# State-space sequence mixer with gating, then expert-routed feed-forward and normalization

A Trainium2 kernel in raw Bass, and a series of changes to it. Each change is traced through the code, then its result is given.

Five engine programs run side by side in one block and are ordered only by semaphores. The first half convolves and gates 256 channels over 8 batches of 512 tokens, using tables of decays and Toeplitz rows in SBUF and the eight PSUM banks for products. The projected tokens are then normalized, given to one of 8 experts and counted in 8 quads of four 128-token tiles: PE counts into bank 6 or 7, the vector engine turns the counts into row numbers, and GpSimd stores each row of `X1` into `slots_dram` with an indirect DMA. SP loads the sorted rows back as 39 blocks, PE transposes and multiplies them with the expert weights, the vector engine normalizes, and GpSimd scatters the result to `out`. Rings of slots (`XS`, `F`, `WS`, `HT`) are reused under counts on semaphores such as `s_up` and `s_out`.

## The inputs

The reference program's inputs, by name, type and shape:

~~~text
L0_attn_hidden_states: float32 [8, 512, 128]
L0_attn_W_in: float32 [512, 128]
L0_attn_conv_w: float32 [256, 4]
L0_attn_conv_b: float32 [256]
L0_attn_log_dt: float32 [256]
L0_attn_log_A_real: float32 [256, 8]
L0_attn_A_imag: float32 [256, 8]
L0_attn_C_re: float32 [256, 8]
L0_attn_C_im: float32 [256, 8]
L0_attn_D: float32 [256]
L0_attn_W_out: float32 [128, 256]
L0_ffn_gate_w: float32 [8, 128]
L0_ffn_gate_b: float32 [8]
L0_ffn_expert_bias: float32 [8]
L0_ffn_w1: float32 [8, 128, 512]
L0_ffn_b1: float32 [8, 512]
L0_ffn_w2: float32 [8, 512, 128]
L0_ffn_b2: float32 [8, 128]
~~~

## The kernel

This version passes the check below. Parts that the changes do not touch are left out, as marked.

~~~python
import math
from contextlib import ExitStack
import numpy as np
import concourse.bass as bass
from concourse import mybir
F32 = mybir.dt.float32
I32 = mybir.dt.int32
U32 = mybir.dt.uint32
ALU = mybir.AluOpType
ACT = mybir.ActivationFunctionType
AX = mybir.AxisListType
P = 128
BATCH, SEQ, DM = 8, 512, 128
CHAN, STATES, TAPS = 256, 8, 4
EXPERTS, DFF = 8, 512
TOKENS = BATCH * SEQ
CHUNK = P
CHUNKS = SEQ // CHUNK
TILES = TOKENS // P
PAIRS = TILES // 2
GH = 8
STRIPS, STRIP = 4, 32
PAIR = GH // STRIPS
GROUPS = CHAN // GH
LAGS = CHUNKS - 1
SCOLS = LAGS * BATCH
KLEN = CHUNK + 1
KROW = 2 * CHUNK
BLOCKS = TILES + EXPERTS - 1
REGION = TOKENS + P
EMPTY_ROW = EXPERTS // 2 * REGION
SLOT_ROWS = EMPTY_ROW + P
FILL_ROWS = 7
FILL_TURNS = SLOT_ROWS // P // FILL_ROWS
FILLS = (5, 5, 5, 4)
KINDS = EXPERTS + 1
MANY = 1000.0
EARLY_QUADS = 5
EARLY_BLOCKS = 12
assert EARLY_BLOCKS <= 4 * EARLY_QUADS - (EXPERTS - 1) and EARLY_BLOCKS % 4 == 0
QUADS = TILES // 4
ROW = DM + 4
TOKEN_COL = DM
NO_TOKEN = 1 << 17
FCH = DFF // P
EPS = 1e-5
MAGIC = float(1.5 * 2 ** 23)
TWO_PI = 6.2831850
QUARTER = float(math.pi / 2)
TURN = float(1.0 / (2.0 * math.pi))
T_SLOTS = 8
LAG_ORDER = (3, 1, 2)
X_BANKS, Z_BANKS = (4, 5, 0, 1), (2, 3, 6, 7)
LEAD = 3
A_BATCH = 4
XPAD = TAPS - 1
FIRST = 2 * GH
EARLY = 14
UP_BANKS, SLOT_BANKS, DOWN_BANKS = (0, 1, 4, 5), (2, 3), (6, 7)
AHEAD = 2
HT_LEAD, F1_LEAD = 3, 2
ROWS_RING, OUT_RING, STAGE_RING, DEEP = 12, 8, 4, 4
X1_RING = 8
assert EARLY_BLOCKS == ROWS_RING and BLOCKS == 3 * ROWS_RING + 3
def wait_past(engine, semaphore, count):
    if not isinstance(count, int) or count > 0:
        engine.wait_ge(semaphore, count)
def wait_apart(engine, semaphore, count):
    if not isinstance(count, int) or count > 0:
        engine.wait_ge(semaphore, count)
        engine.nop(nofuse=True)
def build(nc, hidden_t, w_in_t, conv_w, conv_b, states, d_skip, w_out, gate_w_t,
          gate_b, expert_bias, w1, b1, w2, b2, out):
    kext = nc.dram_tensor("kernel_rows", [CHAN, KROW], F32).ap()
    rows_dram = nc.dram_tensor("decay_and_turns", [2, P * GROUPS], F32).ap()
    toeplitz = bass.AP(kext.tensor, 0, [[1, P], [KROW, CHAN], [1, CHUNK]])
    slots_dram = nc.dram_tensor("dispatched_rows", [SLOT_ROWS, ROW], F32).ap()
    out_rows = out.rearrange("b l d -> (b l) d")
    ctx = ExitStack()
    with ctx:
        def sb(name, shape, dt=F32):
            return ctx.enter_context(nc.sbuf_tensor(name, shape, dt))
        def sem(name):
            return ctx.enter_context(nc.semaphore(name))
        banks = ctx.enter_context(nc.psum_tensor("banks", [P, 8 * 512], F32))
        bank = [banks[:, i * 512:(i + 1) * 512] for i in range(8)]
        def backwards(i, at, count):
            return bass.AP(banks[:, :].tensor, i * 512 + at, [[8 * 512, P], [CHUNK, count], [-1, CHUNK]])
        X = sb("X", [P, CHAN, TILES])
        Z = sb("Z", [P, CHAN, TILES])
        BR = sb("BR", [P, 3 * 4096])
        CR = sb("CR", [P, GROUPS * KLEN])
        TR = sb("TR", [P, T_SLOTS * GH * CHUNK])
        RE = sb("RE", [P, 4096 + 3840])
        RW, EN = RE[:, 0:4096], RE[:, 4096:]
# ... lines 96 to 101 left out
        decay_row = RW[:, 0:2048]
        turns_row = RW[:, 2048:4096]
        decay = RE[:, 0:3 * 2048].rearrange("p (m c) -> p m c", m=LAGS)
        XT = sb("XT", [P, A_BATCH, XPAD + SEQ])
# ... lines 106 to 108 left out
        BC = Wx[:, :, :].rearrange("p t c -> p (t c)").rearrange("p (k m c) -> p k m c", k=2, m=4)
        V = Win[:, 0:2 * GH * SCOLS].rearrange("p (k h c) -> p k h c", k=2, h=GH)
# ... lines 111 to 116 left out
        quarter = sb("quarter", [P, 1])
        tau = sb("tau", [P, LAGS])
        jrow = EN[:, 2976:2976 + KLEN]
        phase = sb("phase", [P, 1])
        epscol = sb("epscol", [P, 1])
        mask16 = sb("mask16", [P, 2 * GH])
        mask8 = sb("mask8", [P, GH])
        Kx = TR[:, 4096:4096 + 2 * KROW].rearrange("p (j c) -> p j c", j=2)
        dskip = sb("dskip", [P, 2])
        ident = sb("ident", [P, P])
        LATE = 2048 + 384
        before = Win[:, 2 * GH * SCOLS:]
        ones = EN[:, 2048:2176]
        w_out_d = cbias[:, :]
        centre = sb("centre", [P, DM + EXPERTS])
        Wo = Wx[:, :, :].rearrange("p t c -> p (t c)")[:, 0:2 * (DM + EXPERTS)].rearrange("p (j c) -> p j c", j=2)
        gwT = sb("gwT", [P, EXPERTS])
        gbias = sb("gbias", [P, 3, EXPERTS])
        XG = EN[:, 2816:3328].rearrange("p (k h t) -> p k h t", k=2, h=GH)
        YT = EN[:, 3328:3840].rearrange("p (k c) -> p k c", k=2)
        GT = RW[:, 0:2048].rearrange("p (s k c) -> p s k c", s=2, k=4)
        square = RW[:, 2048:2048 + DM]
        empty_block = RW[:, 2304:2304 + ROW]
        empty_at = RW[:, 2440:2441].bitcast(U32)
        X1 = TR[:, 0:4 * X1_RING * ROW].rearrange("p (s k c) -> p s k c", s=X1_RING, k=4)
        x1_tokens = TR[:, 0:4 * X1_RING * ROW].rearrange("p (t c) -> p t c", c=ROW)
        ssq = sb("ssq", [P, 2, 4])
        sd = sb("sd", [P, 2, 4])
        rs = sb("rs", [P, 2, 4])
        LG = EN[:, 3712:3744].rearrange("p (k e) -> p k e", k=4)
        first = EN[:, 3744:3776].rearrange("p (k e) -> p k e", k=4)
        top = EN[:, 3776:3784].rearrange("p (i k) -> p i k", i=2)
        def late(at, shape, dt=F32):
            view = CR[:, LATE + 768 + at:LATE + 768 + at + shape]
            return view if dt == F32 else view.bitcast(dt)
        pos = late(216, 4 * X1_RING, U32).rearrange("p (s k) -> p s k", s=X1_RING)
        posf = late(44, 4)
        ebase = EN[:, 2176:2184]
        free_row = EN[:, 2184:2192]
        brow = EN[:, 2200:2200 + BLOCKS + 1]
        row_steps = EN[:, 2240:2240 + (BLOCKS + 1) * KINDS].rearrange("p (b e) -> p b e", e=KINDS)
        back = EN[:, 2608:2608 + KINDS]
        base = EN[:, 2624:2624 + KINDS]
        bexpf = late(136, BLOCKS + 1)
        bexp = late(176, BLOCKS + 1, I32)
        cnt = late(400, 6 * KINDS).rearrange("p (i e) -> p i e", e=KINDS)
        erow = EN[:, 2192:2200]
        bstart = late(264, BLOCKS + 1)
        first_row = late(304, BLOCKS + 1, I32)
        OH = EN[:, 0:80].rearrange("p (s e k) -> p s e k", s=2, e=EXPERTS)
# ... lines 167 to 176 left out
        XS = rows_home[:, 0:ROWS_RING * ROW].rearrange("p (s c) -> p s c", s=ROWS_RING)
        F = rows_home[:, 2048:2048 + OUT_RING * DM].rearrange("p (s c) -> p s c", s=OUT_RING)
        stage_home = Z[:, :, :].rearrange("p t c -> p (t c)")
        WS = stage_home[:, 0:STAGE_RING * DFF].rearrange("p (s c) -> p s c", s=STAGE_RING)
        HT = stage_home[:, 2048:2048 + DEEP * DFF].rearrange("p (s c) -> p s c", s=DEEP)
# ... lines 182 to 238 left out
        s_zs = sem("gates_ready")
        s_z = sem("z_ready")
        s_bt = sem("state_turns_ready")
        s_bw = sem("state_turns_step")
        s_bs = sem("state_sines_ready")
        s_be = sem("state_decay_ready")
        s_t = [sem(f"toeplitz_loaded{k}") for k in range(T_SLOTS)]
        s_bc = sem("group_tables_ready")
        s_s = sem("states_summed")
        s_v = sem("states_ready")
        s_y = sem("group_done")
        s_yc = sem("mixer_output_copied")
        s_tp = sem("gated_transposed")
        s_gt = sem("gated_t_copied")
        s_o = sem("mixer_projected")
        s_sq = sem("squares_summed")
        s_sqrt = sem("root_table_loaded")
        s_sd = sem("deviation_ready")
        s_rs = sem("scale_ready")
        s_x1 = sem("x1_ready")
        s_lg = sem("logits_ready")
        s_top = sem("maxima_ready")
        s_empty = sem("empty_rows_ready")
        s_fill = sem("slots_emptied")
        s_last = sem("last_empty_rows_ready")
        s_empties = sem("last_empty_rows_stored")
        s_pl = sem("places_step")
        s_oh = sem("one_hot_ready")
        s_upto = sem("one_hot_summed")
        s_cp = sem("counts_ready")
        s_pos = sem("positions_ready")
        s_be2 = sem("block_experts_ready")
        s_first = sem("block_rows_ready")
        s_sc = [sem(f"rows_dispatched{k}") for k in range(X1_RING)]
        s_rconst = sem("dispatch_constants_ready")
        s_cconst = sem("counting_constants_ready")
        s_oc = sem("one_hot_constants_ready")
        s_ew = sem("expert_weights_loaded")
        s_xs = [sem(f"slots_loaded{k}") for k in range(ROWS_RING)]
        s_ep = sem("slots_transposed")
        s_ext = sem("slots_t_copied")
        s_up = sem("hidden_summed")
        s_ws = [sem(f"first_weights_staged{k}") for k in range(STAGE_RING)]
        s_b1 = sem("first_biases_loaded")
        s_ht = sem("hidden_ready")
        s_dn = sem("expert_out_summed")
        s_f1 = sem("residual_added_to_block")
        s_f2 = sem("expert_bias_added")
        s_f3 = sem("expert_stats_ready")
        s_f4 = sem("expert_moments_ready")
        s_f5 = sem("expert_deviations_ready")
        s_f6 = sem("expert_scale_ready")
        s_f7 = sem("normalized_ready")
        s_out = [sem(f"out_stored{k}") for k in range(OUT_RING)]
        LOG_DT, LOG_A, A_IM, C_RE, C_IM = range(5)
        (DT, EA, AR, AI, TURNS, TH, EM1, ER, CM1, WR, WI, T1, T2, PP, QQ, AXX, AYY, MX, RAT, PHI, AMP, DEN, T3,
         T4) = range(24)
        def block_of(step, behind):
            n = step - behind
            return n if 0 <= n < BLOCKS else None
        def table_values(engine, which, n, last):
            return nc.values_load_multi_w_load_instructions(
                which[0:1, n:n + 4] if isinstance(n, int) else which[0:1, bass.ds(n, 4)], engines=[engine.engine], min_val=0, max_val=last,
                skip_runtime_bounds_check_because="the table is counted on the chip and clamped to its range")[1]
        def projected(slot, k):
            at = (k % 2) * (DM + EXPERTS)
            return bank[2 + slot * 2 + k // 2][:, at:at + DM + EXPERTS]
        def all_projected(slot, first_col, cols):
            pair = banks[:, (2 + slot * 2) * 512:(4 + slot * 2) * 512].rearrange("p (b c) -> p b c", b=2)
            return pair[:, :, 0:2 * (DM + EXPERTS)].rearrange("p b (k c) -> p b k c", k=2)[:, :, :, first_col:first_col + cols]
        def quad_of(step, behind):
            n = step - behind
            if not 0 <= n < QUADS:
                return None
            return n, n % 2, (n + A_BATCH) % BATCH
        def stage_weights(queue, n, e):
            wait_past(queue, s_up, n - (STAGE_RING - 1))
            queue.dma_start(WS[:, n % STAGE_RING, :], w1.rearrange("e d f -> (e d) f")[bass.ds(e * P, P), :])\
                 .then_inc(s_ws[n % STAGE_RING], 16)
        def load_batch(queue, b):
            slot = b % A_BATCH
            queue.dma_start(XT[:, slot, XPAD:], hidden_t[:, b, :]).then_inc(s_xt[slot], 16)
        block = ctx.enter_context(nc.Block(no_gpsimd_drain=True))
        @block.sync
        def _(sp):
# ... lines 324 to 344 left out
            for b in range(A_BATCH, BATCH):
                turns = FILLS[b - A_BATCH]
                sp.wait_ge(s_a, (b - A_BATCH) * 2 + 2)
                load_batch(sp, b)
                sp.dma_start(rows_of[:, filled:filled + turns, :],
# ... lines 350 to 355 left out
            def load_toeplitz(r, k):
                group = r * T_SLOTS + k
                if not isinstance(r, int):
                    sp.wait_ge(s_tm, group - (T_SLOTS - 1))
                sp.dma_start(Tring[:, k, :, :], toeplitz[:, bass.ds(group * GH, GH), :]).then_inc(s_t[k], 16)
            for k in range(T_SLOTS):
                load_toeplitz(0, k)
# ... lines 363 to 375 left out
            def load_slots(n, row):
                slot, turn = n % ROWS_RING, n // ROWS_RING
                if turn:
                    old = n - ROWS_RING
                    sp.wait_ge(s_out[old % OUT_RING], (old // OUT_RING + 1) * 16)
                sp.dma_start(XS[:, slot, :], slots_dram[bass.ds(row, P), :]).then_inc(s_xs[slot], 16)
            sp.wait_ge(s_be2, 1)
            experts = table_values(sp, bexp, 0, EXPERTS - 1)
# ... lines 384 to 386 left out
            rows = table_values(sp, first_row, 0, last_row)
            sp.wait_ge(s_tp, QUADS * 4)
            for n in range(EARLY_QUADS):
                sp.wait_ge(s_sc[(n + A_BATCH) % BATCH], 64)
            for n in range(4):
                load_slots(n, rows[n])
            for g in range(4, BLOCKS, 4):
                if g == EARLY_BLOCKS:
                    sp.wait_ge(s_be2, 2)
                    sp.wait_ge(s_first, 2)
                    for n in range(EARLY_QUADS, QUADS):
                        sp.wait_ge(s_sc[(n + A_BATCH) % BATCH], 64)
                rows = table_values(sp, first_row, g, last_row)
                experts = table_values(sp, bexp, g, EXPERTS - 1)
# ... lines 401 to 403 left out
            for k in range(OUT_RING):
                sp.wait_ge(s_out[k], 16 * ((BLOCKS - 1 - k) // OUT_RING + 1))
        @block.gpsimd
        def _(pool):
# ... lines 408 to 414 left out
            nc.gpsimd.memset(empties, 0.0).then_inc(s_pstep, 1)
            pool.wait_ge(s_pstep, 2)
            nc.gpsimd.memset(empties.rearrange("p (n c) -> p n c", c=ROW)[:, :, TOKEN_COL].bitcast(U32), NO_TOKEN)\
              .then_inc(s_empty, 1)
            nc.gpsimd.affine_select(out=mask16[:, :], in_=mask16[:, :], compare_op=ALU.is_ge, fill=0.0, base=0,
                                    pattern=[[-STRIP // 2, 2], [-STRIP, STRIPS], [-STATES, PAIR]], channel_multiplier=1).then_inc(s_pstep, 1)
            pool.wait_ge(s_pstep, 3)
            nc.gpsimd.affine_select(out=mask16[:, :], in_=mask16[:, :], compare_op=ALU.is_ge, fill=0.0, base=STATES - 1,
                                    pattern=[[STRIP // 2, 2], [STRIP, STRIPS], [STATES, PAIR]], channel_multiplier=-1).then_inc(s_pstep, 1)
            pool.wait_ge(s_pstep, 4)
            nc.gpsimd.tensor_tensor(mask8[:, :], mask16[:, 0:GH], mask16[:, GH:2 * GH], ALU.add).then_inc(s_const, 1)
            nc.gpsimd.memset(Sel, 0.0).then_inc(s_sel0, 1)
# ... lines 427 to 429 left out
            nc.gpsimd.memset(quarter[:, :], QUARTER).then_inc(s_pstep, 1)
            pool.wait_ge(s_pstep, 5)
            nc.gpsimd.affine_select(out=ident[:, :], in_=ident[:, :], compare_op=ALU.is_equal, fill=0.0, base=0,
                                    pattern=[[-1, P]], channel_multiplier=1).then_inc(s_const, 1)
            def group_tables(r, k):
                g = r * 2 + k
                wait_apart(pool, s_s, g - 1)
                one = bass.ds(g, 1)
                falls = decay.rearrange("p m (s n g) -> p (m s) n g", s=STRIPS, g=GROUPS)[:, :, :, one].rearrange("p m n g -> p m (n g)")
                nc.gpsimd.tensor_tensor(
                    BC[:, k, 0:LAGS, :].rearrange("p m (s r n) -> p (m s) r n", s=STRIPS, r=2),
                    Btab[:, :, :, :, :, one].rearrange("p m s r n g -> p (m s) r (n g)"),
                    falls.unsqueeze(2).to_broadcast([P, LAGS * STRIPS, 2, PAIR * STATES]), ALU.mult).then_inc(s_bc, 1)
            pool.wait_ge(s_c, 2)
            nc.gpsimd.memset(ones, 1.0)
            nc.gpsimd.iota(erow, [[-1, EXPERTS]], base=EXPERTS, channel_multiplier=0, allow_small_or_imprecise_dtypes=True)
            def up_or_down(view, first_up, step_up, first_down, step_down):
                pairs = view.rearrange("p (q r) -> p r q", r=2)
                for r, at, step in ((0, first_up, step_up), (1, first_down, step_down)):
                    nc.gpsimd.iota(pairs[:, r, :], [[step, EXPERTS // 2]], base=at, channel_multiplier=0,
                                   allow_small_or_imprecise_dtypes=True)
            up_or_down(ebase, 0, REGION, 1 - REGION, -REGION)
            up_or_down(free_row, 0, REGION, 1 - REGION, -REGION)
            up_or_down(base[:, 0:EXPERTS], 0, REGION, REGION - P, REGION)
            up_or_down(back[:, 0:EXPERTS], -P, 0, P, 0)
            nc.gpsimd.memset(base[:, EXPERTS:], float(EMPTY_ROW))
            nc.gpsimd.memset(back[:, EXPERTS:], 0.0)
            nc.gpsimd.memset(row_steps[:, :, EXPERTS:], 0.0)
            for r, step in ((0, P), (1, -P)):
                nc.gpsimd.iota(row_steps[:, :, 0:EXPERTS].rearrange("p b (q r) -> p r b q", r=2)[:, r, :, :],
                               [[step, BLOCKS + 1], [0, EXPERTS // 2]], base=0, channel_multiplier=0,
                               allow_small_or_imprecise_dtypes=True)
            nc.gpsimd.iota(brow, [[1, BLOCKS + 1]], base=0, channel_multiplier=0, allow_small_or_imprecise_dtypes=True)
            pool.wait_ge(s_a, PAIRS)
            pool.wait_ge(s_bs, LAGS * 2)
            pool.wait_ge(s_be, LAGS)
            for k in range(2):
                group_tables(0, k)
            with pool.Fori(1, GROUPS // 2) as r:
                for k in range(2):
                    group_tables(r, k)
            def dispatch(s):
                at = quad_of(s, 0)
                if at:
                    n, slot, batch = at
                    wait_apart(pool, s_pos, n + 1)
                    wait_apart(pool, s_x1, n + 1)
                    if n == 0:
                        pool.wait_ge(s_rconst, 1)
                    for k in range(4):
                        pool.indirect_dma_start(slots_dram, bass.IndirectOffsetOnAxis(pos[:, batch, k:k + 1], 0),
                                                X1[:, batch, k, :], None).then_inc(s_sc[batch], 16)
            nc.gpsimd.memset(before, 0.0).then_inc(s_cconst, 1)
            pool.wait_ge(s_cconst, 1)
            nc.gpsimd.affine_select(out=before, in_=before, compare_op=ALU.is_gt, fill=-1.0, base=0, pattern=[[1, P]],
                                    channel_multiplier=-1).then_inc(s_cconst, 1)
            pool.wait_ge(s_yc, GROUPS + LEAD)
            nc.gpsimd.memset(OH[:, :, :, 4], 0.0)
            nc.gpsimd.memset(carry, 1.0).then_inc(s_oc, 1)
            pool.wait_ge(s_oc, 1)
            nc.gpsimd.memset(carry.rearrange("p (e k) -> p e k", e=EXPERTS)[:, :, 0], 0.0).then_inc(s_oc, 1)
            nc.gpsimd.memset(cnt[:, 5, EXPERTS:], 0.0)
            nc.gpsimd.memset(cnt[:, 1, EXPERTS:], MANY)
            nc.gpsimd.memset(x1_tokens[:, :, TOKEN_COL + 1:], 0.0)
            nc.gpsimd.iota(x1_tokens[:, :, TOKEN_COL].bitcast(U32), [[P, TILES]], base=0, channel_multiplier=1)\
              .then_inc(s_rconst, 1)
            nc.gpsimd.iota(empty_at, [[0, 1]], base=EMPTY_ROW, channel_multiplier=1)
            nc.gpsimd.memset(empty_block, 0.0).then_inc(s_last, 1)
            pool.wait_ge(s_last, 1)
            nc.gpsimd.memset(empty_block[:, TOKEN_COL:TOKEN_COL + 1].bitcast(U32), NO_TOKEN).then_inc(s_last, 1)
            pool.wait_ge(s_last, 2)
            pool.wait_ge(s_fill, 16 * len(FILLS))
            pool.indirect_dma_start(slots_dram, bass.IndirectOffsetOnAxis(empty_at, 0), empty_block, None)\
                .then_inc(s_empties, 16)
            for s in range(QUADS):
                dispatch(s)
            pool.wait_ge(s_empties, 16)
            for n in range(BLOCKS):
                slot = n % OUT_RING
                wait_apart(pool, s_f7, n + 1)
                pool.indirect_dma_start(
                    out_rows, bass.IndirectOffsetOnAxis(XS[:, n % ROWS_RING, TOKEN_COL:TOKEN_COL + 1].bitcast(U32), 0),
                    F[:, slot, :], None, bounds_check=TOKENS - 1, oob_is_err=False).then_inc(s_out[slot], 16)
        @block.scalar
        def _(act):
            act.dma_start(Win[:, :], w_in_t).then_inc(s_win, 16)
            for b in range(2):
                load_batch(act, b)
            act.wait_ge(s_params, 16)
            nc.scalar.activation(sm[:, DT, :], prm[:, LOG_DT, :], ACT.Exp).then_inc(s_yt, LEAD)
            nc.scalar.activation(sm[:, EA, :], prm[:, LOG_A, :], ACT.Exp).then_inc(s_exp1, 1)
            act.wait_ge(s_dec, 1)
            nc.scalar.activation(sm[:, TH, :], sm[:, AR, :], ACT.Tanh, scale=0.5).then_inc(s_tanh, 1)
            act.wait_ge(s_ang, 1)
            nc.scalar.activation(smt[:, :, :], smt[:, :, :], ACT.Sin, scale=TWO_PI).then_inc(s_sin1, 1)
            def c_decay(groups):
                for g in groups:
                    last = nc.scalar.activation(Ctab[:, g, :], jrow[:, :], ACT.Exp, scale=sm[:, AR, g:g + 1])
                last.then_inc(s_ce, 1)
            act.wait_ge(s_pad, 2)
            c_decay(range(EARLY))
            act.wait_ge(s_rat, 1)
            nc.scalar.activation(sm[:, PHI, :], sm[:, RAT, :], ACT.Arctan).then_inc(s_atan, 1)
            nc.scalar.activation(sm[:, T4, :], sm[:, T3, :], ACT.Sqrt).then_inc(s_hyp, 1)
            def keep_z(i, k):
                n = i * 4 + k
                if n == PAIRS - 1:
                    act.wait_ge(s_zlast, 1)
                else:
                    act.wait_ge(s_a, n + 1)
                nc.scalar.activation(z_pairs[:, :, k % 2, :, bass.ds(i * 2 + k // 2, 1)].rearrange("p c j b -> p j (c b)"),
                                     bank[Z_BANKS[k]][:, :].rearrange("p (j c) -> p j c", j=2), ACT.Copy).then_inc(s_z, 1)
            def state_sines(i):
                for q, scale, bias in ((1, TWO_PI, 0.0), (0, -TWO_PI, quarter[:, :])):
                    rows = Btab[:, LAG_ORDER[i] - 1, :, q, :, :].rearrange("p s n g -> p s (n g)")
                    act.wait_ge(s_bt, i * 2 + 2)
                    nc.scalar.activation(rows, rows, ACT.Sin, scale=scale, bias=bias).then_inc(s_bs, 1)
            def state_decay(lag):
                nc.scalar.activation(decay[:, lag, :], decay_row, ACT.Exp, scale=tau[:, lag:lag + 1]).then_inc(s_be, 1)
            def c_sines(half):
                part = turnsC[:, half * 16:half * 16 + 16, :].rearrange("p g j -> p (g j)")
                act.wait_ge(s_ct, half + 1)
                nc.scalar.activation(part, part, ACT.Sin, scale=TWO_PI).then_inc(s_cs, 1)
            def c_turns(half):
                act.wait_ge(s_phi, 1)
                for g in range(half * 16, half * 16 + 16):
                    last = nc.scalar.activation(turnsC[:, g, :], jrow[:, :], ACT.Identity, scale=sm[:, TURNS, g:g + 1],
                                                bias=sm[:, PHI, g:g + 1])
                last.then_inc(s_cl, 1)
# ... lines 559 to 589 left out
            def group_input(r, k):
                g = r * 2 + k
                wait_past(act, s_s, g - 1)
                nc.scalar.activation(XG[:, k, :, :], X[:, bass.ds(g * GH, GH), :], ACT.Silu).then_inc(s_xg, 1)
            def group_product(r, k):
                g = r * 2 + k
# ... lines 596 to 608 left out
            def gate_silu(r):
                part = Z[:, bass.ds(r * 2 * GH, 2 * GH), :].rearrange("p c t -> p (c t)")
                nc.scalar.activation(part, part, ACT.Silu).then_inc(s_zs, 1)
            def groups_and_gate(r):
                for k in range(2):
                    group_product(r, k)
                    group_input(r + 1, k)
                gate_silu(r + 1)
# ... lines 617 to 657 left out
            def copy_slots(t, j):
                n = t * DEEP + j
                act.wait_ge(s_ep, n + 1)
                wait_past(act, s_up, n - (DEEP - 1))
                nc.scalar.activation(XsT[:, j % DEEP, :], bank[SLOT_BANKS[j % 2]][:, 0:P], ACT.Copy).then_inc(s_ext, 1)
            def expert_deviations(t, j, part):
                act.wait_ge(s_f4, t * DEEP + (j + 1))
                nc.scalar.activation(esd[:, part], emv[:, part, 1], ACT.Sqrt, bias=epscol[:, :]).then_inc(s_f5, 1)
# ... lines 666 to 697 left out
        def _(dve):
            steps = [0]
            def done(instruction):
                steps[0] += 1
                instruction.then_inc(s_vstep, 1)
                dve.wait_ge(s_vstep, steps[0])
# ... lines 704 to 724 left out
            def bias(i, k):
                n = i * 4 + k
                dve.wait_ge(s_a, n + 1)
                b = bass.ds(i * 2 + k // 2, 1)
                tt(x_pairs[:, :, k % 2, :, b].rearrange("p c j b -> p j (c b)"),
                   bank[X_BANKS[k]][:, :].rearrange("p (j c) -> p j c", j=2),
                   cbias[:, :].unsqueeze(1).to_broadcast([P, 2, CHAN]), ALU.add).then_inc(s_xb, 1)
            def state_turns(i, step):
                lag = tau[:, LAG_ORDER[i] - 1:LAG_ORDER[i]]
                for half in range(2):
# ... lines 735 to 741 left out
                    elif step == 1:
                        ts(cosine, cosine, MAGIC, None, ALU.subtract).then_inc(s_bw, 1)
                    elif step == 2:
                        stt(sine, row, lag, cosine, ALU.mult, ALU.subtract).then_inc(s_bw, 1)
# ... lines 746 to 781 left out
            done(tt(v(T1), v(RAT), v(RAT), ALU.mult))
            ts(v(T3), v(T1), 1.0, None, ALU.add).then_inc(s_rat, 1)
            dve.wait_ge(s_rat, 1)
            done(tt(v(T1), v(EA), v(EA), ALU.mult))
# ... lines 786 to 792 left out
            def reflect(condition, about):
                done(ts(v(T2), v(PHI), -2.0, about, ALU.mult, ALU.add))
                done(tt(v(T2), v(T2), v(T1), ALU.mult))
                done(tt(v(PHI), v(PHI), v(T2), ALU.add))
# ... lines 797 to 802 left out
            dve.wait_ge(s_const, 1)
            ts(v(PHI), v(PHI), phase[:, :], None, ALU.add).then_inc(s_phi, 1)
            dve.wait_ge(s_hyp, 1)
            done(tt(v(AMP), v(T4), v(DEN), ALU.mult))
# ... lines 807 to 810 left out
            def c_fraction(half):
                dve.wait_ge(s_cl, half + 1)
                wait_past(dve, s_ct, half)
                part, whole = turnsC[:, half * 16:half * 16 + 16, :], wholeC
                done(ts(whole, part, MAGIC, MAGIC, ALU.add, ALU.subtract))
                tt(part, part, whole, ALU.subtract).then_inc(s_ct, 1)
            def c_table(half):
                part = slice(half * 16, half * 16 + 16)
                dve.wait_ge(s_ce, 2)
                dve.wait_ge(s_cs, half + 1)
                tt(Ctab[:, part, :], Ctab[:, part, :], turnsC[:, part, :], ALU.mult).then_inc(s_c, 1)
# ... lines 822 to 876 left out
            def output(r, k):
                g = r * 2 + k
                group = X[:, bass.ds(g * GH, GH), :].rearrange("p h t -> p (h t)")
                gates = Z[:, bass.ds(g * GH, GH), :].rearrange("p h t -> p (h t)")
                dve.wait_ge(s_zs, r + 1)
                dve.wait_ge(s_y, g + 2)
                tt(group, bank[4 + k][:, 0:GH * TILES], gates, ALU.mult).then_inc(s_yc, 1)
            dve.wait_ge(s_a, PAIRS)
            dve.wait_ge(s_const, 3)
            dve.wait_ge(s_late, 64)
            ts(centre[:, 0:DM], ident[:, :], 1.0 / DM, None, ALU.subtract).then_inc(s_ctr, 1)
            tt(gbias[:, 2, :], gbias[:, 0, :], gbias[:, 1, :], ALU.add).then_inc(s_ctr, 1)
            states(0, 0)
# ... lines 890 to 902 left out
            def scale(s):
                at = quad_of(s, 1)
                if at:
                    n, slot, batch = at
                    dve.wait_ge(s_sd, n + 1)
                    nc.vector.reciprocal(rs[:, slot, :], sd[:, slot, :]).then_inc(s_rs, 1)
            def each_expert(a):
                return a.unsqueeze(2).to_broadcast([P, 4, EXPERTS])
            def hot(slot):
                return OH[:, slot, :, 0:4].rearrange("p e k -> p k e")
# ... lines 913 to 936 left out
            def normalize_quad(s):
                at = quad_of(s, 1)
                if at:
                    n, slot, batch = at
                    tt(X1[:, batch, :, 0:DM].rearrange("p (b k) c -> p b k c", b=2), all_projected(slot, 0, DM),
                       rs[:, slot, :].rearrange("p (b k) -> p b k", b=2).unsqueeze(3).to_broadcast([P, 2, 2, DM]),
                       ALU.mult).then_inc(s_x1, 1)
            def places(s):
                at = quad_of(s, 2)
                if at:
# ... lines 947 to 956 left out
                    dve.wait_ge(s_pl, n * 4 + 4)
                    stt(pos[:, batch, :], posf, -1.0, posf, ALU.mult, ALU.max).then_inc(s_pos, 1)
            c = lambda i: cnt[:, i, :]
            blocks, taken = c(1)[:, 0:EXPERTS], c(5)[:, 0:EXPERTS]
            def kinds_of(at, end):
                count = end - at
                shape = [P, count, KINDS]
                return (count, lambda a: a.unsqueeze(1).to_broadcast(shape), brow[:, 0:count].unsqueeze(2).to_broadcast(shape),
                        passed[:, 0:count, :], begun[:, 0:count, :], block_rows[:, 0:count, :])
# ... lines 966 to 975 left out
            def experts_of_blocks(at, end):
# ... lines 977 to 980 left out
                done(nc.vector.tensor_reduce(bexpf[:, 0:count], over, AX.X, ALU.add))
                ts(bexp[:, at:end], bexpf[:, 0:count], EXPERTS - 1.0, None, ALU.min).then_inc(s_be2, 2 if at else 1)
                if at:
                    done(tt(c(4), c(3), c(5), ALU.subtract))
            def rows_of_kinds(at, end):
                count, each_kind, each_block, over, under, rows = kinds_of(at, end)
                tt(c(4), c(4) if at else c(3), back, ALU.mult)
                done(tt(under, under, over, ALU.subtract))
                done(tt(c(4), c(4), base, ALU.add))
            def rows_of_blocks(at, end):
                count, each_kind, each_block, over, under, rows = kinds_of(at, end)
                done(tt(rows, row_steps[:, 0:count, :], each_kind(c(4)), ALU.add))
                done(tt(rows, rows, under, ALU.mult))
                done(nc.vector.tensor_reduce(bstart[:, 0:count], rows, AX.X, ALU.add))
                nc.vector.tensor_copy(first_row[:, at:end], bstart[:, 0:count]).then_inc(s_first, 1)
                dve.wait_ge(s_first, 2 if at else 1)
            dve.wait_ge(s_yc, GROUPS + LEAD)
            dve.wait_ge(s_cconst, 2)
            dve.wait_ge(s_oc, 2)
            dve.wait_ge(s_rconst, 1)
            nc.vector.memset(rs[:, 0, :], 1.0).then_inc(s_f1, F1_LEAD)
            dve.wait_ge(s_f1, F1_LEAD)
# ... lines 1003 to 1018 left out
            def residual(n):
                slot = n % OUT_RING
                dve.wait_ge(s_dn, n + 1)
                wait_past(dve, s_out[slot], n // OUT_RING * 16)
                tt(F[:, slot, :], bank[DOWN_BANKS[n % 2]][:, 0:P], XS[:, n % ROWS_RING, 0:DM], ALU.add).then_inc(s_f1, 1)
            def scales_of(n):
                last = min(n + 1, BLOCKS - 1)
                part = slice(n % DEEP, last % DEEP + 1)
                dve.wait_ge(s_f5, n // 2 + 1)
                nc.vector.reciprocal(ers[:, part], esd[:, part]).then_inc(s_f6, 1)
            def second_bias(n, e):
                slot = n % OUT_RING
                dve.wait_ge(s_f1, n + (F1_LEAD + 1))
                tt(F[:, slot, :], F[:, slot, :], B2[:, bass.ds(e, 1), :].rearrange("p e d -> p (e d)"), ALU.add)\
                  .then_inc(s_f2, 1)
            def normalize(n):
                slot, deep = n % OUT_RING, n % DEEP
                dve.wait_ge(s_f6, n // 2 + 1)
                ts(F[:, slot, :], F[:, slot, :], emv[:, deep, 0:1], ers[:, deep:deep + 1], ALU.subtract, ALU.mult)\
                  .then_inc(s_f7, 1)
            def moments(n):
                slot, deep = n % OUT_RING, n % DEEP
                dve.wait_ge(s_f2, n + 1)
                nc.vector.bn_stats(est[:, deep, :], F[:, slot, :]).then_inc(s_f3, 1)
                wait_apart(dve, s_f3, n + 1)
                nc.vector.bn_aggr(emv[:, deep, :], est[:, deep, :]).then_inc(s_f4, 1)
# ... lines 1045 to 1069 left out
        def _(pe):
            mm = nc.tensor.matmul
            def project(i, k):
                n = i * 4 + k
                batch = i * 2 + k // 2
                slot = batch % A_BATCH
                pe.wait_ge(s_xt[slot], (batch // A_BATCH + 1) * 16)
                wait_past(pe, s_xb, n - 3)
                wait_past(pe, s_z, n - 3)
                if i == 3 and k >= 2:
                    pe.wait_ge(s_kx, k - 1)
                def project_x(j):
                    chunk = k % 2 * 2 + j
                    for tap in range(TAPS):
                        at = chunk * CHUNK + tap
                        last = mm(bank[X_BANKS[k]][:, j * CHAN:(j + 1) * CHAN], XT[:, slot, at:at + CHUNK], Wx[:, tap, :],
                                  start=(tap == 0), stop=(tap == TAPS - 1))
                    return last
                def project_z(j):
                    at = XPAD + (k % 2 * 2 + j) * CHUNK
                    return mm(bank[Z_BANKS[k]][:, j * CHAN:(j + 1) * CHAN], XT[:, slot, at:at + CHUNK], Win[:, CHAN:],
                              start=True, stop=True)
# ... lines 1092 to 1148 left out
            def finish(r, k):
# ... lines 1150 to 1158 left out
                mm(y[:, 0:GH * TILES].rearrange("p (h t) -> p h t", h=GH)[:, :, BATCH:], BC[:, slot, LAGS, :],
                   V[:, slot, :, :], start=False, stop=True).then_inc(s_y, 1)
            pe.wait_ge(s_xb, PAIRS - 1)
            pe.wait_ge(s_z, PAIRS - 1)
# ... lines 1163 to 1192 left out
            def output_projection(s):
                at = quad_of(s, 1)
                if at:
                    n, slot, batch = at
                    wait_past(pe, s_x1, n - 1)
                    wait_past(pe, s_sq, (n - 1) * 4)
                    pe.wait_ge(s_wox, 1)
                    pe.wait_ge(s_xt[batch % A_BATCH], 32 + 16 * (batch < A_BATCH))
                    for k in range(4):
                        pe.wait_ge(s_gt, n * 2 + (k // 2 + 1 if n else 2))
                        at = XPAD + k * CHUNK
                        mm(projected(slot, k), XT[:, batch % A_BATCH, at:at + CHUNK], centre[:, :], start=True, stop=False)
# ... lines 1205 to 1207 left out
                        last.then_inc(s_o, 1)
            def count(s):
                at = quad_of(s, 2)
                if at:
                    n, slot, batch = at
                    pe.wait_ge(s_oh, n + 1)
                    pe.wait_ge(s_oc, 2)
                    wait_past(pe, s_pl, (n - 1) * 4)
                    counted = bank[6 + slot][:, 0:40]
                    mm(counted, before[:, :], OH[:, slot, :, :].rearrange("p e k -> p (e k)"), start=True, stop=False)
                    pe.wait_ge(s_upto, n + 1)
                    mm(counted, ones[:, :], upto[:, slot, :], start=False, stop=True).then_inc(s_cp, 1)
            pe.wait_ge(s_cconst, 2)
            for s in range(QUADS + 1):
                if s != 1:
                    transpose_gated(s)
                if s == 2:
                    count(s)
                output_projection(s)
                if s == 1:
                    transpose_gated(s)
                if s != 2:
                    count(s)
            def transpose_slots(r, m):
                n, slot = r * ROWS_RING + m, m % ROWS_RING
                pe.wait_ge(s_xs[slot], (r + (m // ROWS_RING + 1)) * 16)
                wait_past(pe, s_ext, n - 1)
                nc.tensor.transpose(bank[SLOT_BANKS[m % 2]][:, 0:P], XS[:, slot, 0:DM], ident[:, :]).then_inc(s_ep, 1)
            def up(r, m):
                n, stage = r * ROWS_RING + m, m % STAGE_RING
                pe.wait_ge(s_ws[stage], (r * (ROWS_RING // STAGE_RING) + (m // STAGE_RING + 1)) * 16)
                pe.wait_ge(s_ext, n + 1)
                wait_past(pe, s_ht, n + (HT_LEAD - 3))
                for c in range(FCH):
                    last = mm(bank[UP_BANKS[m % 4]][:, c * P:c * P + P], WS[:, stage, c * P:c * P + P], XsT[:, m % DEEP, :],
                              start=True, stop=True)
                last.then_inc(s_up, 1)
            def down(r, m, experts):
                n = r * ROWS_RING + m
                pe.wait_ge(s_ht, n + (HT_LEAD + 1))
                pe.wait_ge(s_f1, n + (F1_LEAD - 1))
                e = bass.ds(experts[m % 4], 1)
                for c in range(FCH):
                    last = mm(bank[DOWN_BANKS[m % 2]][:, 0:P], HT[:, m % DEEP, c * P:c * P + P],
                              W2[:, e, c * DM:(c + 1) * DM].rearrange("p e d -> p (e d)"),
                              start=(c == 0), stop=(c == FCH - 1))
                last.then_inc(s_dn, 1)
            pe.wait_ge(s_sq, (QUADS - 1) * 4)
            pe.wait_ge(s_x1, QUADS - 1)
            count(QUADS + 1)
            transpose_slots(0, 0)
            transpose_slots(0, 1)
            up(0, 0)
            pe.wait_ge(s_ew, 32)
            pe.wait_ge(s_be2, 1)
            pe.wait_ge(s_sq, QUADS * 4)
            pe.wait_ge(s_x1, QUADS)
            transpose_slots(0, 2)
            up(0, 1)
            pe.wait_ge(s_pl, QUADS * 4)
            with pe.Fori(0, BLOCKS // ROWS_RING) as r:
                pe.wait_ge(s_be2, r + 1)
                for m in range(ROWS_RING):
                    transpose_slots(r, m + 3)
                    up(r, m + 2)
                    if m % 4 == 0:
                        experts = table_values(pe, bexp, r * ROWS_RING + m, EXPERTS - 1)
                    down(r, m, experts)
            tail = BLOCKS // ROWS_RING
            up(tail, 2)
            experts = table_values(pe, bexp, BLOCKS - 3, EXPERTS - 1)
            for m in range(3):
                down(tail, m, experts)
_ORDER = ("hidden_t", "w_in_t", "conv_w", "conv_b", "states", "d_skip",
          "w_out", "gate_w_t", "gate_b", "expert_bias", "w1", "b1", "w2", "b2")
def kernel(**inputs):
    import numpy as _np
    import concourse.bacc as _bacc
# ... lines 1286 to 1288 left out
    def by_group(x):
        return x.reshape((GH, GROUPS) + x.shape[1:]).swapaxes(0, 1).reshape(x.shape)
    def by_state(x):
        x = x.reshape(STRIPS, PAIR, GROUPS, STATES).transpose(0, 1, 3, 2).reshape(STRIPS, 1, PAIR * STATES, GROUPS)
        return _np.concatenate([x, x], axis=1).reshape(P, GROUPS)
# ... lines 1294 to 1315 left out
    for name in _ORDER:
        x = _np.ascontiguousarray(laid[name])
        arrays[name] = x
        args.append(nc.dram_tensor(name, x.shape, _mybir.dt.from_np(x.dtype), kind="ExternalInput").ap())
    args.append(nc.dram_tensor("out", (BATCH, SEQ, DM), F32, kind="ExternalOutput").ap())
# ... lines 1321 to 1324 left out
~~~

## The check

Each version is built for the chip and then run in the instruction-level simulator with its race detector on. The run must end, and the outputs must be finite and agree with the reference within bounds. A version can fail by a data race (a PSUM bank conflict among them), a semaphore race, a deadlock, NaN or inf, wrong values, a read of memory that it has not written, or a refusal by the build. The simulator fills memory that was never written with NaN and refuses most reads of bytes that still belong to an earlier tile.

## Change 1, to the kernel above

~~~diff
--- before.py
+++ after.py
@@ -138,6 +138,7 @@
         square = RW[:, 2048:2048 + DM]
         empty_block = RW[:, 2304:2304 + ROW]
         empty_at = RW[:, 2440:2441].bitcast(U32)
+        pause = RW[:, 2560:3072]
         X1 = TR[:, 0:4 * X1_RING * ROW].rearrange("p (s k c) -> p s k c", s=X1_RING, k=4)
         x1_tokens = TR[:, 0:4 * X1_RING * ROW].rearrange("p (t c) -> p t c", c=ROW)
         ssq = sb("ssq", [P, 2, 4])
@@ -260,6 +261,7 @@
         s_top = sem("maxima_ready")
         s_empty = sem("empty_rows_ready")
         s_fill = sem("slots_emptied")
+        s_pause = sem("pause_over")
         s_last = sem("last_empty_rows_ready")
         s_empties = sem("last_empty_rows_stored")
         s_pl = sem("places_step")
@@ -477,6 +479,8 @@
                     if n == 0:
                         pool.wait_ge(s_rconst, 1)
                     for k in range(4):
+                        nc.gpsimd.memset(pause, 0.0).then_inc(s_pause, 1)
+                        pool.wait_ge(s_pause, n * 4 + k + 1)
                         pool.indirect_dma_start(slots_dram, bass.IndirectOffsetOnAxis(pos[:, batch, k:k + 1], 0),
                                                 X1[:, batch, k, :], None).then_inc(s_sc[batch], 16)
             nc.gpsimd.memset(before, 0.0).then_inc(s_cconst, 1)
~~~

The change adds a 512-column view `pause` of `RW` and a semaphore `s_pause`, and puts a GpSimd `memset` of that view and a wait on `s_pause` before each row store in `dispatch`. Two things are to be checked: whether columns 2560 to 3071 of `RW` hold no live data of another buffer while `dispatch` runs, and whether each wait's count `n * 4 + k + 1` equals the memsets issued so far.

`pause` is elements 2560 to 3071 of `RE`, inside the second lag of `decay`, 2048:4096, which earlier held `turns_row`. ACT's `state_decay` writes `decay`, and Pool waits for all three lags with `pool.wait_ge(s_be, LAGS)`. The reader is `group_tables`, issued on Pool ahead of `dispatch`. By the Trainium skill's page "GPSIMD Engine Reference", each core serves the same 16 partitions of every instruction and starts the next when its share is done, so the memset cannot overtake those reads. The late cuts of `RW` in the printed lines are `GT` 0:2048, `square` 2048:2176, `empty_block` 2304:2436 and `empty_at` 2440. `pause` begins past all four.

Each pass of `for k in range(4)` issues one memset that adds 1 to `s_pause`. `dispatch` takes n from 0 to 7 in order, so 4n + k + 1 memsets stand before each wait: 1 at the first, 32 at the last. The wait needs only Pool's own memset, so it ends, and the store still follows `s_pos` and `s_x1`.

Verdict: it passes the check.

Result: the version passed the check.

## Change 2, to the kernel above

~~~diff
--- before.py
+++ after.py
@@ -1254,10 +1254,13 @@
                 last.then_inc(s_dn, 1)
             pe.wait_ge(s_sq, (QUADS - 1) * 4)
             pe.wait_ge(s_x1, QUADS - 1)
-            count(QUADS + 1)
             transpose_slots(0, 0)
             transpose_slots(0, 1)
             up(0, 0)
+            count(QUADS)
+            transpose_slots(0, 2)
+            up(0, 1)
+            count(QUADS + 1)
             pe.wait_ge(s_ew, 32)
             pe.wait_ge(s_be2, 1)
             pe.wait_ge(s_sq, QUADS * 4)
~~~

The change places `count(QUADS + 1)` after `up(0, 0)` and adds calls of `count(QUADS)`, `transpose_slots(0, 2)` and `up(0, 1)` before it. Two things are to be checked: whether `s_cp`, `s_ep` and `s_up` each get exactly the increments that their waiters count on, and whether the slots these transposes and products wait for can arrive before `count(QUADS + 1)` has run.

`count` ends with a product that adds 1 to `s_cp`. The loop `for s in range(QUADS + 1)` already calls it for s = 2 to 8, which `quad_of(s, 2)` turns into quads 0 to 6. The added `count(QUADS)` is n = 6 again, so `s_cp` reaches 9 for eight quads. `transpose_slots(0, 2)` and `up(0, 1)` also remain further down, which gives `s_ep` and `s_up` one increment too many. The first slots wait on SP for `s_be2` 1, `s_tp` 32 and `s_sc` of quads 0 to 4, printed waits, none of them on quad 7's `count`.

The repeated call breaks first. Its slot is 6 % 2 = 0, so it writes `bank[6]`, where `places` reads quad 6's counts after the first call. The guard `wait_past(pe, s_pl, (n - 1) * 4)` asks for 20, the steps of quads 0 to 4; quad 6 takes `s_pl` from 24 to 28. `s_oh` and `s_x1` at 7 count other instructions. PE can write the bank during the vector engine's read, a collision that the Trainium skill's page "PSUM — Partial Sum Buffer" says is not arbitrated. The surplus increments come after this write on PE.

Verdict: it fails with a data race.

Result: the version failed with a data race.

~~~text
PsumBankConflict: PSUM bank conflict (core 0): PE WRITE(banks) and the earlier DVE READ(banks) both use PSUM bank 6, partitions 0-31, and nothing orders them: the earlier instruction is DVE instruction #304 and engine PE is only synchronized with DVE instructions through #301. Two engines may not access one 2048-byte PSUM bank within the same 32-partition quadrant at the same time, reads included and whether or not their bytes overlap (here partitions 0-127 on DVE and 0-127 on PE): the bank is one single-ported RAM per partition and the hardware does not arbitrate. On trn2 the NEFF runs to completion and NRT reports TRAINIUM_NC_ERROR_TYPE_PSUM_COLLISION (NRT_EXEC_COMPLETED_WITH_ERR, code 1004), a colliding read can return corrupted data and a colliding Activation or DVE write is mostly dropped; measured for every pairing of a PE write, an Activation read or write and a DVE read or write in one block, clean across quadrants and across banks. Order the two with a semaphore wait, or put them on different banks. (neuron-cc's scheduler fences such pairs, in a pass concourse does not run; Tile serializes the accesses to each PSUM bank.)
[cut]
~~~

## Change 3, to the kernel above

~~~diff
--- before.py
+++ after.py
@@ -36,9 +36,11 @@
 KINDS = EXPERTS + 1
 MANY = 1000.0
 EARLY_QUADS = 5
+PHASE_QUADS = (5, 8)
 EARLY_BLOCKS = 12
 assert EARLY_BLOCKS <= 4 * EARLY_QUADS - (EXPERTS - 1) and EARLY_BLOCKS % 4 == 0
 QUADS = TILES // 4
+PAUSE, SHORT_PAUSE, PAUSED_STORES = 128, 128, 24
 ROW = DM + 4
 TOKEN_COL = DM
 NO_TOKEN = 1 << 17
@@ -138,6 +140,7 @@
         square = RW[:, 2048:2048 + DM]
         empty_block = RW[:, 2304:2304 + ROW]
         empty_at = RW[:, 2440:2441].bitcast(U32)
+        pause = RW[:, 2560:2560 + PAUSE]
         X1 = TR[:, 0:4 * X1_RING * ROW].rearrange("p (s k c) -> p s k c", s=X1_RING, k=4)
         x1_tokens = TR[:, 0:4 * X1_RING * ROW].rearrange("p (t c) -> p t c", c=ROW)
         ssq = sb("ssq", [P, 2, 4])
@@ -260,6 +263,7 @@
         s_top = sem("maxima_ready")
         s_empty = sem("empty_rows_ready")
         s_fill = sem("slots_emptied")
+        s_pause = sem("pause_over")
         s_last = sem("last_empty_rows_ready")
         s_empties = sem("last_empty_rows_stored")
         s_pl = sem("places_step")
@@ -468,17 +472,27 @@
             with pool.Fori(1, GROUPS // 2) as r:
                 for k in range(2):
                     group_tables(r, k)
-            def dispatch(s):
-                at = quad_of(s, 0)
-                if at:
-                    n, slot, batch = at
-                    wait_apart(pool, s_pos, n + 1)
-                    wait_apart(pool, s_x1, n + 1)
-                    if n == 0:
-                        pool.wait_ge(s_rconst, 1)
-                    for k in range(4):
-                        pool.indirect_dma_start(slots_dram, bass.IndirectOffsetOnAxis(pos[:, batch, k:k + 1], 0),
-                                                X1[:, batch, k, :], None).then_inc(s_sc[batch], 16)
+            pauses = [0]
+            def apart(columns):
+                pauses[0] += 1
+                nc.gpsimd.memset(pause[:, 0:columns], 0.0).then_inc(s_pause, 1)
+                pool.wait_ge(s_pause, pauses[0])
+            def quad_ready(n):
+                wait_apart(pool, s_pos, n + 1)
+                wait_apart(pool, s_x1, n + 1)
+            def dispatch(n, k):
+                batch = (n + A_BATCH) % BATCH
+                apart(PAUSE if n < PHASE_QUADS[0] else SHORT_PAUSE)
+                pool.indirect_dma_start(slots_dram, bass.IndirectOffsetOnAxis(pos[:, batch, k:k + 1], 0),
+                                        X1[:, batch, k, :], None).then_inc(s_sc[batch], 16)
+            def store(n):
+                slot = n % OUT_RING
+                wait_apart(pool, s_f7, n + 1)
+                if n < PAUSED_STORES:
+                    apart(SHORT_PAUSE)
+                pool.indirect_dma_start(
+                    out_rows, bass.IndirectOffsetOnAxis(XS[:, n % ROWS_RING, TOKEN_COL:TOKEN_COL + 1].bitcast(U32), 0),
+                    F[:, slot, :], None, bounds_check=TOKENS - 1, oob_is_err=False).then_inc(s_out[slot], 16)
             nc.gpsimd.memset(before, 0.0).then_inc(s_cconst, 1)
             pool.wait_ge(s_cconst, 1)
             nc.gpsimd.affine_select(out=before, in_=before, compare_op=ALU.is_gt, fill=-1.0, base=0, pattern=[[1, P]],
@@ -501,15 +515,13 @@
             pool.wait_ge(s_fill, 16 * len(FILLS))
             pool.indirect_dma_start(slots_dram, bass.IndirectOffsetOnAxis(empty_at, 0), empty_block, None)\
                 .then_inc(s_empties, 16)
-            for s in range(QUADS):
-                dispatch(s)
+            for n in range(QUADS):
+                quad_ready(n)
+                for k in range(4):
+                    dispatch(n, k)
             pool.wait_ge(s_empties, 16)
             for n in range(BLOCKS):
-                slot = n % OUT_RING
-                wait_apart(pool, s_f7, n + 1)
-                pool.indirect_dma_start(
-                    out_rows, bass.IndirectOffsetOnAxis(XS[:, n % ROWS_RING, TOKEN_COL:TOKEN_COL + 1].bitcast(U32), 0),
-                    F[:, slot, :], None, bounds_check=TOKENS - 1, oob_is_err=False).then_inc(s_out[slot], 16)
+                store(n)
         @block.scalar
         def _(act):
             act.dma_start(Win[:, :], w_in_t).then_inc(s_win, 16)
~~~

The change splits the GpSimd code into `quad_ready`, `dispatch` and `store`, puts a `memset` of `pause` with a wait before each dispatch and the first 24 stores, and drops the wait on `s_rconst`. Two things are to be checked: whether `RW` columns 2560 to 2687 hold no live data during those memsets, and whether the token columns of `X1` are ordered before the first dispatch.

`pause` is `RW` 2560:2688, inside the second lag of `decay`. ACT's writes there are awaited by `pool.wait_ge(s_be, LAGS)`, and `group_tables` reads them on Pool ahead of any `apart`. The late cuts `GT`, `square`, `empty_block` and `empty_at` end at column 2441, below the memsets. There are 32 memsets in `dispatch` and 24 in `store`; `pauses[0]` rises by one with each, so the waits run from 1 to 56 and equal the memsets issued.

Pool itself writes the token columns, by the memset of `TOKEN_COL + 1:` and the iota of `TOKEN_COL`. The memset of `empty_block` follows them on Pool, and `pool.wait_ge(s_last, 1)` waits for it. The Trainium skill's page "GPSIMD Engine Reference" has each core finish its share before the next instruction, and completion needs all eight cores' writes landed. That wait therefore covers the iota, without `s_rconst`, before the first dispatch. The vector engine also still passes `dve.wait_ge(s_rconst, 1)` before any call of `places` or `normalize_quad`, so `s_pos` and `s_x1` at 1 follow the iota as well. The other columns and the row numbers are covered by `s_x1` and `s_pos` at n + 1 in `quad_ready`.

Verdict: it passes the check.

Result: the version passed the check.
